# A change to a kernel

A Trainium2 kernel in Tile for eight cores. Each change is traced through the code before it is run; then its result is given, and at the end why.

## The inputs

From the reference program:

~~~python
kernel_name = 'mk_conv_seq_d2_conv_nhwc256_95fdbd'
~~~

The reference program's inputs, by name, type and shape, before any split over the cores:

~~~text
x: bfloat16 [4, 64, 256, 256]
L0_conv_z: bfloat16 [1, 256, 33]
L0_conv_Xw1: bfloat16 [33, 64]
L0_conv_Xb1: bfloat16 [64]
L0_conv_Xw2: bfloat16 [64, 64]
L0_conv_Xb2: bfloat16 [64]
L0_conv_Xw3: bfloat16 [64, 64]
L0_conv_Xb3: bfloat16 [64]
L0_conv_Xwo: bfloat16 [64, 64]
L0_conv_Xfreq: bfloat16 [1, 64]
L0_conv_Yw1: bfloat16 [33, 64]
L0_conv_Yb1: bfloat16 [64]
L0_conv_Yw2: bfloat16 [64, 64]
L0_conv_Yb2: bfloat16 [64]
L0_conv_Yw3: bfloat16 [64, 64]
L0_conv_Yb3: bfloat16 [64]
L0_conv_Ywo: bfloat16 [64, 64]
L0_conv_Yfreq: bfloat16 [1, 64]
L0_conv_bias: bfloat16 [64]
~~~

## The kernel

This version passes the check below.

~~~python
import math
import numpy as np
import ml_dtypes
import concourse.bass as bass
from concourse import mybir
from concourse.libnrt import PhysicalAddress, get_dma_mask_from_physical, logical_to_physical_core_id
BF = mybir.dt.bfloat16
F32 = mybir.dt.float32
ALU = mybir.AluOpType
ACT = mybir.ActivationFunctionType
POOL = mybir.EngineType.Pool
B, C, H, W = 4, 64, 256, 256
NCH = 8
NSAMP = -(-B * H * W // 9)
OFF = [4 * b % 9 for b in range(B)]
PW = 1160
IX = 136
MAGIC = 12582912.0
ROWS = 4096
def input_shard_spec():
    ax = ("core_a", "core_b", "hbm")
    return {
        "L0_conv_Xwo": (None, ax),
        "L0_conv_Ywo": (None, ax),
    }
def few(mask, n=4):
    bits = [i for i in range(32) if mask >> i & 1][:n]
    return sum(1 << i for i in bits)
def _decay_table():
    t = np.linspace(0.0, 1.0, 256).astype(np.float32)
    deltas = np.linspace(math.log(0.01) / 1.5, math.log(0.01) / 0.3, 64).astype(np.float32)
    d = np.exp(-t[None, :] * np.abs(deltas)[:, None]).astype(np.float32)
    tab = np.zeros((8, 16, 256), np.float32)
    for r in range(8):
        tab[r, 0:8] = d[8 * r:8 * r + 8] / 512.0
        tab[r, 8:16] = d[8 * r:8 * r + 8]
    return tab.reshape(128, 256)
def rev(ap, start, n):
    return bass.AP(ap.tensor, ap.offset + start, [list(ap.ap[0]), [-1, n]])
def kernel(tc, ins, outs):
    nc = tc.nc
    out = outs[0]
    x = ins["x"]
    L = lambda n: ins["L0_conv_" + n]
    dec_d = nc.inline_tensor(_decay_table(), name="decay_tab")
    idb_d = nc.inline_tensor(np.eye(128, dtype=np.float32).astype(ml_dtypes.bfloat16), name="ident_b")
    idf_np = np.zeros((128, 4, 64), np.float32)
    idf_np[0:64, 0] = idf_np[64:128, 0] = np.eye(64)
    idf_np[0:64, 1] = idf_np[0:64, 2] = 1.5 * np.eye(64)
    idf_np[0:64, 3] = 0.01 * np.eye(64)
    idf_d = nc.inline_tensor(idf_np.reshape(128, 256), name="ident_f")
    yd = [nc.dram_tensor(f"yd{b}", [NCH, H * W], BF) for b in range(B)]
    pid = nc.sync.partition_id()
    keep = tc.sbuf_pool(name="keep", bufs=1)
    keepp = keep.__enter__()
    X = [keepp.tile([128, ROWS], BF, name=f"X{b}") for b in range(B)]
    O = X
    Xr = [keepp.tile([128, ROWS], BF, name=f"Xr{b}") for b in range(B)]
    BD = keepp.tile([128, 128], BF, name="BD")
    BR = keepp.tile([128, 128], BF, name="BR")
    nb = keepp.tile([128, 1], F32, name="nb")
    psA = tc.psum_pool(name="psA", bufs=2)
    psa = psA.__enter__()
    convc = tc.sbuf_pool(name="conv", bufs=1)
    cp = convc.__enter__()
    xs = [cp.tile([128, NCH, 2, 256], BF, name=f"xs{b}") for b in range(B)]
    A = [cp.tile([128, 2, PW], BF, name=f"A{c}") for c in range(NCH)]
    TX = [cp.tile([128, 256], BF, name=f"TX{c}") for c in range(NCH)]
    TY = [cp.tile([128, 424], BF, name=f"TY{c}") for c in range(NCH)]
    XS = cp.tile([128, 9, NCH, 32], BF, name="XS")
    Cs = cp.tile([128, 8, NCH, 36], BF, name="Cs")
    Z = cp.tile([128, 9, NCH, 36], BF, name="Z")
    idx = cp.tile([128, 432], BF, name="idx")
    idb = idx[:, IX:IX + 128]
    bcol = cp.tile([128, 1], BF, name="bcol")
    bcolf = cp.tile([128, 1], F32, name="bcolf")
    idf = cp.tile([128, 4, 64], F32, name="idf")
    z_sb = cp.tile([128, 2, 33], BF, name="z_sb")
    zT = cp.tile([33, 256], F32, name="zT")
    W1b = cp.tile([33, 128], BF, name="W1b")
    W1 = cp.tile([33, 128], F32, name="W1")
    W23b = cp.tile([128, 2, 64], BF, name="W23b")
    WOb = cp.tile([128, 8], BF, name="WOb")
    W2 = cp.tile([128, 128], F32, name="W2")
    W3 = cp.tile([128, 128], F32, name="W3")
    WO = cp.tile([128, 16], F32, name="WO")
    brow = cp.tile([1, 3, 128], BF, name="brow")
    ones1 = cp.tile([1, 128], BF, name="ones1")
    browf = cp.tile([1, 3, 128], F32, name="browf")
    ones1f = cp.tile([1, 256], F32, name="ones1f")
    frow = cp.tile([1, 128], BF, name="frow")
    fqB = cp.tile([128, 128], F32, name="fqB")
    biasb = cp.tile([1, 8], BF, name="biasb")
    biasc = cp.tile([128, 8], F32, name="biasc")
    dec = cp.tile([16, 256], F32, name="dec")
    hrev = cp.tile([16, 512], BF, name="hrev")
    G = cp.tile([128, 65], F32, name="G")
    Gall = cp.tile([128, 8, 65], F32, name="Gall")
    ones64 = cp.tile([64, 128], F32, name="ones64")
    sched = tc.manual_schedule()
    sched.__enter__()
    sy, sc, gp = nc.sync, nc.scalar, nc.gpsimd
    zd = L("z") if len(L("z").shape) == 2 else L("z")[0]
    def load_x(b, h):
        src = x[b, bass.ds(pid * NCH + 4 * h, 4)].rearrange("c (k p) w -> p (c k) w", p=128)
        sy.dma_start(out=xs[b][:, 4 * h:4 * h + 4], in_=src)
    def load_rows(b):
        for q in range(2):
            src = x[b, :, bass.ds(pid * 32 + 16 * q, 16), :].rearrange("c r w -> c (r w)")
            sy.dma_start(out=Xr[b][64 * q:64 * q + 64, :], in_=src)
    nc.vector.memset(ones1[:], 1.0)
    nc.vector.memset(ones1f[:], 1.0)
    sc.dma_start(out=idb, in_=idb_d[:, :])
    sy.dma_start(out=z_sb[:], in_=zd.rearrange("(a p) e -> p a e", p=128))
    gp.dma_start(out=frow[0:1, 0:64], in_=L("Xfreq")[:, :])
    gp.dma_start(out=frow[0:1, 64:128], in_=L("Yfreq")[:, :])
    sc.dma_start(out=W1b[:, 0:64], in_=L("Xw1")[:, :])
    sy.dma_start(out=W1b[:, 64:128], in_=L("Yw1")[:, :])
    for k, n in enumerate("XY"):
        sc.dma_start(out=brow[0:1, 0, 64 * k:64 * k + 64], in_=L(f"{n}b1")[None, :])
    warm = cp.tile([1, 8], F32, name="warm")
    nc.scalar.activation(warm[:], ones1[0:1, 0:8], ACT.Sin)
    for l in range(1, 3):
        for k, n in enumerate("XY"):
            gp.dma_start(out=brow[0:1, l, 64 * k:64 * k + 64], in_=L(f"{n}b{l + 1}")[None, :])
    load_x(0, 0)
    for k, n in enumerate("XY"):
        sy.dma_start(out=W23b[64 * k:64 * k + 64, 0, :], in_=L(n + "w2")[:, :])
    load_x(1, 0)
    for k, n in enumerate("XY"):
        sy.dma_start(out=W23b[64 * k:64 * k + 64, 1, :], in_=L(n + "w3")[:, :])
    load_x(2, 0)
    for k, n in enumerate("XY"):
        sy.dma_start(out=WOb[64 * k:64 * k + 64, :], in_=L(n + "wo")[:, :])
    sy.dma_start(out=dec[:], in_=dec_d[bass.ds(pid * 16, 16), :])
    sy.dma_start(out=biasb[:], in_=L("bias")[bass.ds(pid * NCH, NCH)][None, :])
    load_x(3, 0)
    nc.vector.memset(W2[:], 0.0)
    nc.vector.memset(W3[:], 0.0)
    nc.vector.memset(WO[:], 0.0)
    gp.memset(idx[:, 0:IX], 0.0)
    gp.memset(idx[:, IX + 128:432], 0.0)
    gp.memset(hrev[:, 256:512], 0.0)
    gp.memset(XS[:, :, :, 29:32], 0.0)
    gp.memset(XS[:, 4:9, :, 0], 0.0)
    for c in range(NCH):
        gp.memset(TY[c][:, 0:8], 0.0)
        gp.memset(TY[c][:, 264:424], 0.0)
        for k in range(2):
            a = A[c][:, k, :]
            gp.memset(bass.AP(a.tensor, a.offset + 256, [list(a.ap[0]), [288, 4], [1, 40]]), 0.0)
    gp.memset(Z[:, 8, :, :], 1.0)
    gp.memset(ones64[:], 1.0)
    gp.memset(BD[:], 0.0)
    gp.memset(BR[:], 0.0)
    with tc.sbuf_pool(name="mlp", bufs=2) as mp:
        pz = psa.tile([33, 256], BF, name="pz", tag="m")
        for a in range(2):
            nc.tensor.transpose(pz[:, 128 * a:128 * a + 128], z_sb[:, a, :], idb)
        nc.vector.tensor_copy(zT[:], pz[:])
        pf = psa.tile([128, 128], F32, name="pf", tag="c")
        nc.tensor.matmul(pf[:], ones1[:], frow[:], start=True, stop=True)
        nc.vector.tensor_scalar(fqB[:], pf[:], 1.0 / (2.0 * math.pi), None, ALU.mult)
        nc.vector.tensor_tensor(W1[:], W1b[:], fqB[0:33, :], ALU.mult)
        pms = [psa.tile([128, 256], F32, name="pm", tag=t) for t in ("s1", "s2", "c")]
        def scaled_bias(l):
            nc.vector.tensor_tensor(browf[:, l, :], brow[:, l, :], fqB[0:1, :], ALU.mult)
            nc.tensor.matmul(pms[l][:], browf[0:1, l, :], ones1f[:], start=True, stop=False)
        scaled_bias(0)
        def widen(l):
            for k in range(2):
                p = slice(64 * k, 64 * k + 64)
                if l < 2:
                    nc.vector.tensor_tensor((W2, W3)[l][p, p], W23b[p, l, :], fqB[p, p], ALU.mult)
                else:
                    nc.vector.tensor_copy(WO[p, 8 * k:8 * k + 8], WOb[p, :])
        hprev = [zT[:, 0:128], zT[:, 128:256]]
        for l, Wl in enumerate((W1, W2, W3)):
            hn = []
            for f in range(2):
                nc.tensor.matmul(pms[l][:, 128 * f:128 * f + 128], Wl[:], hprev[f], start=False, stop=(f == 1))
            for f in range(2):
                pm = pms[l][:, 128 * f:128 * f + 128]
                t = mp.tile([128, 128], F32, name="t", tag=f"t{f}")
                nf = mp.tile([128, 128], F32, name="nf", tag=f"nf{f}")
                h = mp.tile([128, 128], F32, name="h", tag=f"h{f}")
                nc.vector.tensor_scalar(t[:], pm, MAGIC, None, ALU.add)
                nc.vector.scalar_tensor_tensor(nf[:], t[:], MAGIC, pm, ALU.subtract, ALU.subtract)
                nc.scalar.activation(h[:], nf[:], ACT.Sin, scale=-6.283185)
                hn.append(h[:])
            if l < 2:
                scaled_bias(l + 1)
            hprev = hn
            widen(l)
        po = psa.tile([16, 256], F32, name="po", tag="m")
        for f in range(2):
            nc.tensor.matmul(po[:, 128 * f:128 * f + 128], WO[:], hprev[f], start=True, stop=True)
        nc.vector.tensor_tensor(rev(hrev[:, :], 255, 256), po[:], dec[:], ALU.mult)
    def strip_src(row):
        s = hrev[row:row + 1, :]
        return bass.AP(s.tensor, s.offset, [list(s.ap[0]), [1, 128], [1, 256]])
    def strips(c):
        sy.dma_start(out=TX[c][:], in_=strip_src(c))
        gp.dma_start(out=TY[c][:, 8:264], in_=strip_src(8 + c))
    load_x(0, 1)
    strips(0)
    strips(1)
    for c in range(2, 5):
        load_x(c - 1, 1)
        strips(c)
    for c in range(5, NCH):
        strips(c)
    sc.dma_start(out=bcol[0:64, :], in_=L("bias")[:, None])
    sc.dma_start(out=bcol[64:128, :], in_=L("bias")[:, None])
    for b in range(B):
        load_rows(b)
    sc.dma_start(out=idf[:], in_=idf_d[:, :].rearrange("p (a s) -> p a s", a=4))
    pb = psa.tile([128, 8], F32, name="pb", tag="m")
    nc.tensor.matmul(pb[:], ones1[:], biasb[:], start=True, stop=True)
    nc.vector.tensor_copy(biasc[:], pb[:])
    gp.tensor_copy(bcolf[:], bcol[:])
    def sampled_x(h):
        for t in range(3):
            px = psa.tile([128, 3, 4, 32], F32, name="px", tag="c")
            for u in range(3):
                s = 3 * t + u
                i0 = 0 if s < 4 else 1
                for hc in range(2):
                    for b in range(B):
                        j = IX + (2 * s) % 9 - OFF[b] - 128 * hc
                        xv = xs[b][:, 4 * h, hc, :]
                        src = bass.AP(xv.tensor, xv.offset + s + 252 - 9 * i0, [list(xv.ap[0]), [512, 4], [-9, 29 - i0]])
                        nc.tensor.matmul(px[32 * b:32 * b + 32, u, :, i0:29], idx[:, j:j + 280:9], src, start=(hc == 0), stop=(hc == 1))
            bb = biasc[:, 4 * h:4 * h + 4]
            for s0, s1, i0 in ((3 * t, min(3 * t + 3, 4), 0), (max(3 * t, 4), 3 * t + 3, 1)):
                if s1 <= s0:
                    continue
                bv = bass.AP(bb.tensor, bb.offset, [list(bb.ap[0]), [0, s1 - s0], [1, 4], [0, 29 - i0]])
                nc.vector.tensor_tensor(XS[:, s0:s1, 4 * h:4 * h + 4, i0:29], px[:, s0 - 3 * t:s1 - 3 * t, :, i0:29], bv, ALU.mult)
    def stage1(c, b):
        p1 = psa.tile([128, 2, 256], F32, name="p1", tag=("s1", "s2")[b % 2])
        for wc in range(2):
            nc.tensor.matmul(p1[:, wc, :], xs[b][:, c, 0, 128 * wc:128 * wc + 128], rev(TX[c][:, :], 255, 256), start=True, stop=False)
            nc.tensor.matmul(p1[:, wc, 128:256], xs[b][:, c, 1, 128 * wc:128 * wc + 128], rev(TX[c][:, :], 255, 128), start=False, stop=True)
        o = 288 * b + OFF[b]
        if b % 2:
            nc.vector.tensor_copy(A[c][:, :, o:o + 256], p1[:])
        else:
            nc.scalar.copy(A[c][:, :, o:o + 256], p1[:])
    def sampled(c):
        pc = psa.tile([128, 8, 36], F32, name="pc", tag="c")
        for t in range(3):
            n = (16, 4)[t == 2]
            for k in range(3):
                for g in range(4):
                    s, m0 = (8, 32 * g) if t == 2 else (4 * t + g, 0)
                    r = (2 * s) % 9
                    if k < 2:
                        j = 8 + 3 - s + 128 * k
                        lhs = TY[c][:, j:j + 280:9]
                        av = A[c][:, k, :]
                        src = bass.AP(av.tensor, av.offset + r + 9 * m0, [list(av.ap[0]), [9 * n, 8], [9, n]])
                    else:
                        lhs = XS[:, s, c, :]
                        src = idx[:, IX + m0:IX + m0 + 8 * n].rearrange("p (d j) -> p d j", d=8)
                    nc.tensor.matmul(pc[32 * g:32 * g + 32, :, 16 * t:16 * t + n], lhs, src, start=(k == 0), stop=(k == 2))
        if c % 2:
            nc.vector.tensor_copy(Cs[:, :, c, :], pc[:])
        else:
            nc.scalar.copy(Cs[:, :, c, :], pc[:])
    sampled_x(0)
    pwm = psa.tile([128, 256], F32, name="pwm", tag="m")
    for _ in range(6):
        nc.tensor.matmul(pwm[:], idb, idx[:, 0:256], start=True, stop=True)
    for c in range(NCH):
        for b in range(B):
            stage1(c, b)
        if c == 3:
            sampled_x(1)
        if c % 2 == 0 and c > 0:
            sampled(c - 2)
            sampled(c - 1)
    sampled(NCH - 2)
    sampled(NCH - 1)
    nc.scalar.activation(warm[:], ones1[0:1, 0:8], ACT.Sqrt)
    images = iter([(b, c) for b in range(B) for c in range(NCH)])
    done = [0] * B
    sent = [False] * B
    pair = [None]
    def bulk(n=1, act=None):
        for _ in range(n):
            b, c = next(images)
            on_act = (c % 2 == 0) if act is None else act
            p2 = psa.tile([128, 2, 256], F32, name="p2", tag=("s1", "s2")[c % 2])
            o = 288 * b + OFF[b]
            for e in range(2):
                nc.tensor.matmul(p2[:, e, :], A[c][:, 0, o + 128 * e:o + 128 * e + 128], rev(TY[c][:, :], 8 + 255, 256), start=True, stop=False)
                nc.tensor.matmul(p2[:, e, 128:256], A[c][:, 1, o + 128 * e:o + 128 * e + 128], rev(TY[c][:, :], 8 + 255, 128), start=False, stop=True)
            if c % 2 == 0:
                pair[0] = yp.tile([128, 2, 2, 256], BF, name="y", tag="y")
            y = pair[0]
            (nc.scalar.copy if on_act else nc.vector.tensor_copy)(y[:, c % 2], p2[:])
            if c % 2:
                dst = yd[b][c - 1:c + 1].rearrange("c (e p w) -> p (c e) w", e=2, w=256)
                sy.dma_start(out=dst, in_=y[:].rearrange("p c e w -> p (c e) w"))
            done[b] += 1
    def apply(b):
        for k in range(8):
            pa = psa.tile([128, 512], F32, name="pa", tag=("s1", "s2")[k % 2])
            f = slice(512 * k, 512 * k + 512)
            nc.tensor.matmul(pa[:], BR[:], Xr[b][:, f], start=True, stop=False)
            nc.tensor.matmul(pa[:], BD[:], X[b][:, f], start=False, stop=True)
            o = O[b][:, 512 * k:512 * k + 512]
            if k % 2 == 0:
                nc.scalar.activation(o, pa[:], ACT.Identity, bias=nb[:])
            else:
                nc.vector.tensor_scalar(o, pa[:], nb[:], None, ALU.add)
    ov = out.rearrange("b c h w -> b c (h w)")
    def store_piece(r, b, tile, f0, f1):
        dst = ov[b, :, 2 * r * ROWS:2 * (r + 1) * ROWS].rearrange("c (q f) -> q c f", q=2)[:, :, f0:f1]
        sy.dma_start(out=dst, in_=tile[:, f0:f1])
    def store(b):
        for h in range(2):
            store_piece(0, b, O[b], 2048 * h, 2048 * h + 2048)
    yp_c = tc.sbuf_pool(name="yp", bufs=4)
    yp = yp_c.__enter__()
    np_c = tc.sbuf_pool(name="nsp", bufs=2)
    npl = np_c.__enter__()
    with tc.collective(replica_groups=[list(range(8))], shared_outs=[Z[:], Gall[:]] + [t[:] for t in X], sems=6) as cc:
        inc = cc.remote_dma_broadcast_einops(Z[:, 0:8], Cs[:], remote_sem=cc.sems[0], rearrange="R p S c j -> S p R c j")
        cc.wait_inc(cc.sems[0], inc, acquire=[Z[:]])
        def send_bulk(b):
            sent[b] = True
            i = cc.remote_dma_broadcast_einops(X[b][:], yd[b][:, :], remote_sem=cc.sems[2 + b], rearrange="R c (S q f) -> S (q R c) f", sizes={"q": 2, "f": ROWS})
            cc.wait_inc(cc.sems[2 + b], i, acquire=[X[b][:]])
        bulk(8)
        pg = psa.tile([128, 72], F32, name="pg", tag="c")
        for j in range(36):
            nc.tensor.matmul(pg[64 * (j % 2):64 * (j % 2) + 64, :], Z[:, 0:8, :, j].rearrange("p r c -> p (r c)"), Z[:, 0:9, :, j].rearrange("p r c -> p (r c)"), start=(j < 2), stop=(j >= 34))
        nc.scalar.copy(G[:], pg[:, 0:65])
        inc = cc.remote_dma_broadcast_einops(Gall[:], G[:], remote_sem=cc.sems[1], repeat="R p f -> S p R f")
        cc.wait_inc(cc.sems[1], inc, acquire=[Gall[:]])
        bulk(8)
        send_bulk(0)
        I64, I15, I15x2, I001 = idf[0:64, 0, :], idf[0:64, 1, :], idf[0:64, 1:3, :].rearrange("p a f -> p (a f)"), idf[0:64, 3, :]
        def fill(n=1):
            bulk(n, act=False)
            for b in range(1, B):
                if done[b] == 8 and not sent[b]:
                    send_bulk(b)
        def small(name, shape):
            return npl.tile(shape, F32, name=name, tag=name)
        def product(name, P, R, n=64):
            t = psa.tile([64, n], F32, name=name, tag="m")
            nc.tensor.matmul(t[:], I15, R, start=True, stop=False)
            nc.tensor.matmul(t[:], P, R, start=False, stop=True)
            return t
        gr = small("gr", [128, 65])
        nc.vector.tensor_reduce(gr[:], Gall[:].rearrange("p r f -> p f r"), mybir.AxisListType.X, ALU.add)
        pgs = psa.tile([64, 65], F32, name="pgs", tag="m")
        nc.tensor.matmul(pgs[:], idf[:, 0, :], gr[:], start=True, stop=True)
        cov = small("cov", [64, 64])
        nc.vector.scalar_tensor_tensor(cov[:], pgs[:, 0:64], 1.0 / NSAMP, I001, ALU.mult, ALU.add)
        Zc = small("Zc0", [64, 65])
        nc.scalar.mul(Zc[:, 64:65], pgs[:, 64:65], 1.0 / NSAMP)
        nc.scalar.copy(Zc[:, 0:64], I64)
        sq = small("sq", [64, 64])
        rss = small("rss", [64, 1])
        nc.vector.scalar_tensor_tensor(sq[:], cov[:], 1.0, cov[:], ALU.mult, ALU.mult, accum_out=rss[:])
        pc2 = psa.tile([64, 64], F32, name="pc2", tag="m")
        nc.tensor.matmul(pc2[:], cov[:], cov[:], start=True, stop=True)
        pn = psa.tile([128, 1], F32, name="pn", tag="c")
        nc.tensor.matmul(pn[:], ones64[:], rss[:], start=True, stop=True)
        nrm = small("nrm", [128, 2])
        inv = small("inv", [128, 2])
        C2 = small("C2", [64, 64])
        C3 = small("C3", [64, 64])
        nc.scalar.activation(nrm[:, 0:1], pn[:], ACT.Sqrt)
        nc.scalar.copy(C2[:], pc2[:])
        nc.vector.reciprocal(inv[:, 0:1], nrm[:, 0:1])
        pc3 = psa.tile([64, 64], F32, name="pc3", tag="m")
        nc.tensor.matmul(pc3[:], cov[:], C2[:], start=True, stop=True)
        a = inv[0:64, 0:1]
        ch = small("ch", [64, 64])
        nc.vector.tensor_scalar(ch[:], cov[:], -1.125, None, ALU.mult)
        P0 = small("P0", [64, 64])
        nc.vector.tensor_scalar(P0[:], cov[:], a, -0.5, ALU.mult, ALU.mult)
        nc.vector.tensor_scalar(C3[:], pc3[:], a, -0.125, ALU.mult, ALU.mult)
        nc.vector.scalar_tensor_tensor(C3[:], C2[:], 0.75, C3[:], ALU.mult, ALU.add)
        nc.vector.scalar_tensor_tensor(C3[:], C3[:], a, ch[:], ALU.mult, ALU.add)
        P = small("P1", [64, 64])
        nc.vector.tensor_scalar(P[:], C3[:], a, None, ALU.mult)
        fill(2)
        nc.scalar.activation(nrm[:, 1:2], nrm[:, 0:1], ACT.Sqrt)
        nc.vector.reciprocal(inv[:, 1:2], nrm[:, 1:2])
        pz0 = product("pz0", P0[:], Zc[:], 65)
        Zc = small("Zc1", [64, 65])
        nc.vector.tensor_copy(Zc[:], pz0[:])
        for it in range(1, 4):
            pS = product("pS", P[:], P[:])
            S = small(f"S{it}", [64, 64])
            nc.scalar.copy(S[:], pS[:])
            fill()
            pP = product("pP", P[:], S[:])
            Pn = small(f"P{it + 1}", [64, 2, 64])
            if it < 3:
                nc.scalar.copy(Pn[:, 0, :], pP[:])
            else:
                pv = pP[:]
                nc.scalar.copy(Pn[:], bass.AP(pv.tensor, pv.offset, [list(pv.ap[0]), [0, 2], [1, 64]]))
            pZ = product("pZ", P[:], Zc[:], 65)
            Zc = small(f"Zc{it + 1}", [64, 65])
            nc.vector.tensor_copy(Zc[:], pZ[:])
            if it < 3:
                fill()
            P = Pn[:, 0, :]
        pD = psa.tile([128, 65], F32, name="pD", tag="m")
        nc.tensor.matmul(pD[:], I15x2, Zc[:], start=True, stop=False)
        nc.tensor.matmul(pD[:], Pn[:].rearrange("p a f -> p (a f)"), Zc[:], start=False, stop=True)
        nc.vector.tensor_scalar(BD[0:64, 0:64], pD[0:64, 0:64], inv[0:64, 1:2], None, ALU.mult)
        nc.vector.tensor_scalar(BD[64:128, 64:128], pD[64:128, 0:64], inv[64:128, 1:2], None, ALU.mult)
        nc.scalar.mul(BR[0:64, 0:64], BD[0:64, 0:64], bcolf[0:64, :])
        nc.scalar.mul(BR[64:128, 64:128], BD[64:128, 64:128], bcolf[64:128, :])
        nc.vector.tensor_scalar(nb[:], pD[:, 64:65], inv[:, 1:2], -1.0, ALU.mult, ALU.mult)
        apply(0)
        with tc.If(pid == 0):
            store(0)
        for b in range(B):
            bulk(8 - done[b])
            if not sent[b]:
                send_bulk(b)
        apply(1)
    np_c.__exit__(None, None, None)
    yp_c.__exit__(None, None, None)
    convc.__exit__(None, None, None)
    apply(2)
    apply(3)
    with tc.If(pid == 0):
        for b in range(1, B):
            store(b)
    sched.__exit__(None, None, None)
    with tc.sbuf_pool(name="slots", bufs=1) as slp:
        slot = [[slp.tile([128, ROWS], BF, name=f"sl{k}_{b}") for b in range(B)] for k in range(4)]
        slot += [[nc.dram_tensor(f"sd{k}_{b}", [128, ROWS], BF) for b in range(B)] for k in range(3)]
        def gather(pairs):
            outs_ = [slot[k][b][:] for _, k in pairs for b in range(B)]
            with tc.collective(replica_groups=[list(range(8))], shared_outs=outs_, sems=len(outs_)) as g:
                for arm in tc.SwitchCoreId([POOL], n=256):
                    base = arm.logical - arm.logical % 8
                    rank = arm.logical % 8
                    phys = [logical_to_physical_core_id(base + r, arm.node_id_4, trn_type="TRN2") for r in range(8)]
                    dpa = PhysicalAddress.from_phys(phys[0])
                    mask = [few(get_dma_mask_from_physical(phys[r], phys[0]), 8) for r in range(8)]
                    mine = [k for r, k in pairs if r == rank]
                    for n_, (r, k) in enumerate(pairs):
                        if r != rank:
                            continue
                        for b in range(B):
                            g.remote_dma(slot[k][b][:], O[b][:], remote_sem=g.sems[n_ * B + b], pid=dpa.pnc, routing_id=dpa.rid, dma_engine_mask=mask[r])
                    if not mine:
                        g.wait_entry_barrier(synchronizes=[nb[:]])
                    if rank == 0:
                        for n_, (r, k) in enumerate(pairs):
                            for b in range(B):
                                g.wait_inc(g.sems[n_ * B + b], bin(mask[r]).count("1"), acquire=[slot[k][b][:]])
            with tc.If(pid == 0):
                near = [(r, k, b) for b in range(B) for r, k in pairs if r < 4]
                far = [(r, k, b) for b in range(B) for r, k in pairs if r >= 4]
                while near or far:
                    for group in (near, far):
                        if group:
                            r, k, b = group.pop(0)
                            store_piece(r, b, slot[k][b], 0, ROWS)
        gather([(1, 0), (2, 1), (3, 2), (4, 3), (5, 4), (6, 5), (7, 6)])
    psA.__exit__(None, None, None)
    keep.__exit__(None, None, None)
~~~

## The check

Each version is built for the chip and then run in the instruction-level simulator with its race detector on. The run must end, and the outputs must be finite and agree with the reference within bounds. A version can fail by a data race, a semaphore race, a deadlock, NaN or inf, wrong values, a read of memory that it has not written, or a refusal by the build. The simulator fills memory that was never written with NaN and refuses most reads of bytes that still belong to an earlier tile. Tile gives a tile its slot at its first write; tiles of one tag take their slots in the order in which the code first writes them, while other ready work may be reordered; a deadlock over slots is found when the kernel is built.

## Change 1, to the kernel above

~~~diff
--- before.py
+++ after.py
@@ -23,9 +23,6 @@
         "L0_conv_Xwo": (None, ax),
         "L0_conv_Ywo": (None, ax),
     }
-def few(mask, n=4):
-    bits = [i for i in range(32) if mask >> i & 1][:n]
-    return sum(1 << i for i in bits)
 def _decay_table():
     t = np.linspace(0.0, 1.0, 256).astype(np.float32)
     deltas = np.linspace(math.log(0.01) / 1.5, math.log(0.01) / 0.3, 64).astype(np.float32)
@@ -55,10 +52,13 @@
     keepp = keep.__enter__()
     X = [keepp.tile([128, ROWS], BF, name=f"X{b}") for b in range(B)]
     O = X
-    Xr = [keepp.tile([128, ROWS], BF, name=f"Xr{b}") for b in range(B)]
+    Xr = {b: keepp.tile([128, ROWS], BF, name=f"Xr{b}") for b in (2, 3)}
+    early = [keepp.tile([128, ROWS], BF, name=f"early{k}") for k in range(4)]
     BD = keepp.tile([128, 128], BF, name="BD")
     BR = keepp.tile([128, 128], BF, name="BR")
     nb = keepp.tile([128, 1], F32, name="nb")
+    flag = keepp.tile([1, 8], F32, name="flag")
+    flags = [keepp.tile([1, 8, 8], F32, name=f"flags{k}") for k in range(4)]
     psA = tc.psum_pool(name="psA", bufs=2)
     psa = psA.__enter__()
     convc = tc.sbuf_pool(name="conv", bufs=1)
@@ -75,18 +75,18 @@
     bcol = cp.tile([128, 1], BF, name="bcol")
     bcolf = cp.tile([128, 1], F32, name="bcolf")
     idf = cp.tile([128, 4, 64], F32, name="idf")
-    z_sb = cp.tile([128, 2, 33], BF, name="z_sb")
-    zT = cp.tile([33, 256], F32, name="zT")
-    W1b = cp.tile([33, 128], BF, name="W1b")
-    W1 = cp.tile([33, 128], F32, name="W1")
+    z_sb = cp.tile([128, 2, 34], BF, name="z_sb")
+    zT = cp.tile([34, 256], F32, name="zT")
+    W1b = cp.tile([34, 128], BF, name="W1b")
+    W1 = cp.tile([34, 128], F32, name="W1")
     W23b = cp.tile([128, 2, 64], BF, name="W23b")
     WOb = cp.tile([128, 8], BF, name="WOb")
     W2 = cp.tile([128, 128], F32, name="W2")
     W3 = cp.tile([128, 128], F32, name="W3")
     WO = cp.tile([128, 16], F32, name="WO")
-    brow = cp.tile([1, 3, 128], BF, name="brow")
+    brow = cp.tile([1, 2, 128], BF, name="brow")
     ones1 = cp.tile([1, 128], BF, name="ones1")
-    browf = cp.tile([1, 3, 128], F32, name="browf")
+    browf = cp.tile([1, 2, 128], F32, name="browf")
     ones1f = cp.tile([1, 256], F32, name="ones1f")
     frow = cp.tile([1, 128], BF, name="frow")
     fqB = cp.tile([128, 128], F32, name="fqB")
@@ -108,21 +108,29 @@
         for q in range(2):
             src = x[b, :, bass.ds(pid * 32 + 16 * q, 16), :].rearrange("c r w -> c (r w)")
             sy.dma_start(out=Xr[b][64 * q:64 * q + 64, :], in_=src)
+    wz = cp.tile([128, 256], BF, name="wz")
+    nc.vector.memset(wz[:], 0.0)
     nc.vector.memset(ones1[:], 1.0)
+    def keep_warm(n):
+        t = psa.tile([128, 256], F32, name="wt", tag="m")
+        for _ in range(n):
+            nc.tensor.matmul(t[:], wz[:, 0:128], wz[:], start=True, stop=True)
     nc.vector.memset(ones1f[:], 1.0)
+    nc.vector.memset(z_sb[:, :, 33], 1.0)
+    gp.memset(flag[:], 0.0)
     sc.dma_start(out=idb, in_=idb_d[:, :])
-    sy.dma_start(out=z_sb[:], in_=zd.rearrange("(a p) e -> p a e", p=128))
+    sy.dma_start(out=z_sb[:, :, 0:33], in_=zd.rearrange("(a p) e -> p a e", p=128))
     gp.dma_start(out=frow[0:1, 0:64], in_=L("Xfreq")[:, :])
     gp.dma_start(out=frow[0:1, 64:128], in_=L("Yfreq")[:, :])
-    sc.dma_start(out=W1b[:, 0:64], in_=L("Xw1")[:, :])
-    sy.dma_start(out=W1b[:, 64:128], in_=L("Yw1")[:, :])
+    sc.dma_start(out=W1b[0:33, 0:64], in_=L("Xw1")[:, :])
+    sy.dma_start(out=W1b[0:33, 64:128], in_=L("Yw1")[:, :])
     for k, n in enumerate("XY"):
-        sc.dma_start(out=brow[0:1, 0, 64 * k:64 * k + 64], in_=L(f"{n}b1")[None, :])
+        sc.dma_start(out=W1b[33:34, 64 * k:64 * k + 64], in_=L(f"{n}b1")[None, :])
     warm = cp.tile([1, 8], F32, name="warm")
     nc.scalar.activation(warm[:], ones1[0:1, 0:8], ACT.Sin)
     for l in range(1, 3):
         for k, n in enumerate("XY"):
-            gp.dma_start(out=brow[0:1, l, 64 * k:64 * k + 64], in_=L(f"{n}b{l + 1}")[None, :])
+            gp.dma_start(out=brow[0:1, l - 1, 64 * k:64 * k + 64], in_=L(f"{n}b{l + 1}")[None, :])
     load_x(0, 0)
     for k, n in enumerate("XY"):
         sy.dma_start(out=W23b[64 * k:64 * k + 64, 0, :], in_=L(n + "w2")[:, :])
@@ -154,19 +162,20 @@
     gp.memset(BD[:], 0.0)
     gp.memset(BR[:], 0.0)
     with tc.sbuf_pool(name="mlp", bufs=2) as mp:
-        pz = psa.tile([33, 256], BF, name="pz", tag="m")
+        keep_warm(10)
+        pz = psa.tile([34, 256], BF, name="pz", tag="m")
         for a in range(2):
             nc.tensor.transpose(pz[:, 128 * a:128 * a + 128], z_sb[:, a, :], idb)
         nc.vector.tensor_copy(zT[:], pz[:])
         pf = psa.tile([128, 128], F32, name="pf", tag="c")
         nc.tensor.matmul(pf[:], ones1[:], frow[:], start=True, stop=True)
         nc.vector.tensor_scalar(fqB[:], pf[:], 1.0 / (2.0 * math.pi), None, ALU.mult)
-        nc.vector.tensor_tensor(W1[:], W1b[:], fqB[0:33, :], ALU.mult)
+        nc.vector.tensor_tensor(W1[:], W1b[:], fqB[0:34, :], ALU.mult)
         pms = [psa.tile([128, 256], F32, name="pm", tag=t) for t in ("s1", "s2", "c")]
-        def scaled_bias(l):
-            nc.vector.tensor_tensor(browf[:, l, :], brow[:, l, :], fqB[0:1, :], ALU.mult)
-            nc.tensor.matmul(pms[l][:], browf[0:1, l, :], ones1f[:], start=True, stop=False)
-        scaled_bias(0)
+        fb = fqB[0:1, :]
+        fv = bass.AP(fb.tensor, fb.offset, [list(fb.ap[0]), [0, 2], [1, 128]])
+        nc.vector.tensor_tensor(browf[:], brow[:], fv, ALU.mult)
+        keep_warm(4)
         def widen(l):
             for k in range(2):
                 p = slice(64 * k, 64 * k + 64)
@@ -178,7 +187,7 @@
         for l, Wl in enumerate((W1, W2, W3)):
             hn = []
             for f in range(2):
-                nc.tensor.matmul(pms[l][:, 128 * f:128 * f + 128], Wl[:], hprev[f], start=False, stop=(f == 1))
+                nc.tensor.matmul(pms[l][:, 128 * f:128 * f + 128], Wl[:], hprev[f], start=(l == 0), stop=(l == 0 or f == 1))
             for f in range(2):
                 pm = pms[l][:, 128 * f:128 * f + 128]
                 t = mp.tile([128, 128], F32, name="t", tag=f"t{f}")
@@ -189,7 +198,8 @@
                 nc.scalar.activation(h[:], nf[:], ACT.Sin, scale=-6.283185)
                 hn.append(h[:])
             if l < 2:
-                scaled_bias(l + 1)
+                nc.tensor.matmul(pms[l + 1][:], browf[0:1, l, :], ones1f[:], start=True, stop=False)
+            keep_warm(3 + 3 * (l == 2))
             hprev = hn
             widen(l)
         po = psa.tile([16, 256], F32, name="po", tag="m")
@@ -210,11 +220,11 @@
         strips(c)
     for c in range(5, NCH):
         strips(c)
-    sc.dma_start(out=bcol[0:64, :], in_=L("bias")[:, None])
-    sc.dma_start(out=bcol[64:128, :], in_=L("bias")[:, None])
-    for b in range(B):
+    sy.dma_start(out=bcol[0:64, :], in_=L("bias")[:, None])
+    sy.dma_start(out=bcol[64:128, :], in_=L("bias")[:, None])
+    for b in (2, 3):
         load_rows(b)
-    sc.dma_start(out=idf[:], in_=idf_d[:, :].rearrange("p (a s) -> p a s", a=4))
+    sy.dma_start(out=idf[:], in_=idf_d[:, :].rearrange("p (a s) -> p a s", a=4))
     pb = psa.tile([128, 8], F32, name="pb", tag="m")
     nc.tensor.matmul(pb[:], ones1[:], biasb[:], start=True, stop=True)
     nc.vector.tensor_copy(biasc[:], pb[:])
@@ -269,9 +279,7 @@
         else:
             nc.scalar.copy(Cs[:, :, c, :], pc[:])
     sampled_x(0)
-    pwm = psa.tile([128, 256], F32, name="pwm", tag="m")
-    for _ in range(6):
-        nc.tensor.matmul(pwm[:], idb, idx[:, 0:256], start=True, stop=True)
+    keep_warm(6)
     for c in range(NCH):
         for b in range(B):
             stage1(c, b)
@@ -283,33 +291,38 @@
     sampled(NCH - 2)
     sampled(NCH - 1)
     nc.scalar.activation(warm[:], ones1[0:1, 0:8], ACT.Sqrt)
-    images = iter([(b, c) for b in range(B) for c in range(NCH)])
-    done = [0] * B
-    sent = [False] * B
-    pair = [None]
-    def bulk(n=1, act=None):
-        for _ in range(n):
-            b, c = next(images)
-            on_act = (c % 2 == 0) if act is None else act
-            p2 = psa.tile([128, 2, 256], F32, name="p2", tag=("s1", "s2")[c % 2])
-            o = 288 * b + OFF[b]
-            for e in range(2):
-                nc.tensor.matmul(p2[:, e, :], A[c][:, 0, o + 128 * e:o + 128 * e + 128], rev(TY[c][:, :], 8 + 255, 256), start=True, stop=False)
-                nc.tensor.matmul(p2[:, e, 128:256], A[c][:, 1, o + 128 * e:o + 128 * e + 128], rev(TY[c][:, :], 8 + 255, 128), start=False, stop=True)
-            if c % 2 == 0:
-                pair[0] = yp.tile([128, 2, 2, 256], BF, name="y", tag="y")
-            y = pair[0]
-            (nc.scalar.copy if on_act else nc.vector.tensor_copy)(y[:, c % 2], p2[:])
-            if c % 2:
-                dst = yd[b][c - 1:c + 1].rearrange("c (e p w) -> p (c e) w", e=2, w=256)
-                sy.dma_start(out=dst, in_=y[:].rearrange("p c e w -> p (c e) w"))
-            done[b] += 1
+    todo = {b: list(range(NCH)) for b in range(B)}
+    pair = {}
+    def image(b, act, queue):
+        c = todo[b].pop(0)
+        count[0] += 1
+        p2 = psa.tile([128, 2, 256], F32, name="p2", tag=("s1", "s2")[count[0] % 2])
+        o = 288 * b + OFF[b]
+        for e in range(2):
+            nc.tensor.matmul(p2[:, e, :], A[c][:, 0, o + 128 * e:o + 128 * e + 128], rev(TY[c][:, :], 8 + 255, 256), start=True, stop=False)
+            nc.tensor.matmul(p2[:, e, 128:256], A[c][:, 1, o + 128 * e:o + 128 * e + 128], rev(TY[c][:, :], 8 + 255, 128), start=False, stop=True)
+        if c % 2 == 0:
+            pair[b] = yp.tile([128, 2, 2, 256], BF, name="y", tag="y")
+        y = pair[b]
+        if b < 2:
+            nc.vector.scalar_tensor_tensor(y[:, c % 2], xs[b][:, c], biasc[:, c:c + 1], p2[:], ALU.mult, ALU.add)
+        else:
+            (nc.scalar.copy if act else nc.vector.tensor_copy)(y[:, c % 2], p2[:])
+        if c % 2:
+            dst = yd[b][c - 1:c + 1].rearrange("c (e p w) -> p (c e) w", e=2, w=256)
+            queue.dma_start(out=dst, in_=y[:].rearrange("p c e w -> p (c e) w"))
+    count = [0]
+    def on_dve(queue=sy):
+        image(0 if todo[0] else 1, False, queue)
+    def on_act(queue=sy):
+        image(2 if todo[2] else 3, True, queue)
     def apply(b):
         for k in range(8):
             pa = psa.tile([128, 512], F32, name="pa", tag=("s1", "s2")[k % 2])
             f = slice(512 * k, 512 * k + 512)
-            nc.tensor.matmul(pa[:], BR[:], Xr[b][:, f], start=True, stop=False)
-            nc.tensor.matmul(pa[:], BD[:], X[b][:, f], start=False, stop=True)
+            if b >= 2:
+                nc.tensor.matmul(pa[:], BR[:], Xr[b][:, f], start=True, stop=False)
+            nc.tensor.matmul(pa[:], BD[:], X[b][:, f], start=(b < 2), stop=True)
             o = O[b][:, 512 * k:512 * k + 512]
             if k % 2 == 0:
                 nc.scalar.activation(o, pa[:], ACT.Identity, bias=nb[:])
@@ -322,32 +335,46 @@
     def store(b):
         for h in range(2):
             store_piece(0, b, O[b], 2048 * h, 2048 * h + 2048)
-    yp_c = tc.sbuf_pool(name="yp", bufs=4)
+    yp_c = tc.sbuf_pool(name="yp", bufs=5)
     yp = yp_c.__enter__()
     np_c = tc.sbuf_pool(name="nsp", bufs=2)
     npl = np_c.__enter__()
-    with tc.collective(replica_groups=[list(range(8))], shared_outs=[Z[:], Gall[:]] + [t[:] for t in X], sems=6) as cc:
+    with tc.collective(replica_groups=[list(range(8))], shared_outs=[Z[:], Gall[:], X[0][:], X[1][:]], sems=4) as cc:
         inc = cc.remote_dma_broadcast_einops(Z[:, 0:8], Cs[:], remote_sem=cc.sems[0], rearrange="R p S c j -> S p R c j")
         cc.wait_inc(cc.sems[0], inc, acquire=[Z[:]])
-        def send_bulk(b):
-            sent[b] = True
-            i = cc.remote_dma_broadcast_einops(X[b][:], yd[b][:, :], remote_sem=cc.sems[2 + b], rearrange="R c (S q f) -> S (q R c) f", sizes={"q": 2, "f": ROWS})
-            cc.wait_inc(cc.sems[2 + b], i, acquire=[X[b][:]])
-        bulk(8)
+        def send_bulk(h, b, sem):
+            i = h.remote_dma_broadcast_einops(X[b][:], yd[b][:, :], remote_sem=sem, rearrange="R c (S q f) -> S (q R c) f", sizes={"q": 2, "f": ROWS})
+            h.wait_inc(sem, i, acquire=[X[b][:]])
+        for _ in range(4):
+            on_dve()
+            on_act()
         pg = psa.tile([128, 72], F32, name="pg", tag="c")
         for j in range(36):
             nc.tensor.matmul(pg[64 * (j % 2):64 * (j % 2) + 64, :], Z[:, 0:8, :, j].rearrange("p r c -> p (r c)"), Z[:, 0:9, :, j].rearrange("p r c -> p (r c)"), start=(j < 2), stop=(j >= 34))
         nc.scalar.copy(G[:], pg[:, 0:65])
         inc = cc.remote_dma_broadcast_einops(Gall[:], G[:], remote_sem=cc.sems[1], repeat="R p f -> S p R f")
         cc.wait_inc(cc.sems[1], inc, acquire=[Gall[:]])
-        bulk(8)
-        send_bulk(0)
+        on_act()
+        on_dve()
+        on_act()
+        on_dve()
+        gr = npl.tile([128, 65], F32, name="gr", tag="gr")
+        nc.vector.tensor_reduce(gr[:], Gall[:].rearrange("p r f -> p f r"), mybir.AxisListType.X, ALU.add)
+        on_act()
+        on_act()
+        keep_warm(6)
         I64, I15, I15x2, I001 = idf[0:64, 0, :], idf[0:64, 1, :], idf[0:64, 1:3, :].rearrange("p a f -> p (a f)"), idf[0:64, 3, :]
         def fill(n=1):
-            bulk(n, act=False)
-            for b in range(1, B):
-                if done[b] == 8 and not sent[b]:
-                    send_bulk(b)
+            for _ in range(n):
+                if todo[0] or todo[1]:
+                    first = bool(todo[0])
+                    on_dve()
+                    if first and not todo[0]:
+                        send_bulk(cc, 0, cc.sems[2])
+                    if not todo[1]:
+                        send_bulk(cc, 1, cc.sems[3])
+                else:
+                    on_act()
         def small(name, shape):
             return npl.tile(shape, F32, name=name, tag=name)
         def product(name, P, R, n=64):
@@ -355,10 +382,9 @@
             nc.tensor.matmul(t[:], I15, R, start=True, stop=False)
             nc.tensor.matmul(t[:], P, R, start=False, stop=True)
             return t
-        gr = small("gr", [128, 65])
-        nc.vector.tensor_reduce(gr[:], Gall[:].rearrange("p r f -> p f r"), mybir.AxisListType.X, ALU.add)
         pgs = psa.tile([64, 65], F32, name="pgs", tag="m")
         nc.tensor.matmul(pgs[:], idf[:, 0, :], gr[:], start=True, stop=True)
+        keep_warm(4)
         cov = small("cov", [64, 64])
         nc.vector.scalar_tensor_tensor(cov[:], pgs[:, 0:64], 1.0 / NSAMP, I001, ALU.mult, ALU.add)
         Zc = small("Zc0", [64, 65])
@@ -371,6 +397,7 @@
         nc.tensor.matmul(pc2[:], cov[:], cov[:], start=True, stop=True)
         pn = psa.tile([128, 1], F32, name="pn", tag="c")
         nc.tensor.matmul(pn[:], ones64[:], rss[:], start=True, stop=True)
+        keep_warm(5)
         nrm = small("nrm", [128, 2])
         inv = small("inv", [128, 2])
         C2 = small("C2", [64, 64])
@@ -393,6 +420,10 @@
         fill(2)
         nc.scalar.activation(nrm[:, 1:2], nrm[:, 0:1], ACT.Sqrt)
         nc.vector.reciprocal(inv[:, 1:2], nrm[:, 1:2])
+        ib = small("ib", [128, 1])
+        ninv = small("ninv", [128, 1])
+        nc.vector.tensor_tensor(ib[:], inv[:, 1:2], bcolf[:], ALU.mult)
+        nc.vector.tensor_scalar(ninv[:], inv[:, 1:2], -1.0, None, ALU.mult)
         pz0 = product("pz0", P0[:], Zc[:], 65)
         Zc = small("Zc1", [64, 65])
         nc.vector.tensor_copy(Zc[:], pz0[:])
@@ -402,75 +433,91 @@
             nc.scalar.copy(S[:], pS[:])
             fill()
             pP = product("pP", P[:], S[:])
-            Pn = small(f"P{it + 1}", [64, 2, 64])
-            if it < 3:
-                nc.scalar.copy(Pn[:, 0, :], pP[:])
-            else:
-                pv = pP[:]
-                nc.scalar.copy(Pn[:], bass.AP(pv.tensor, pv.offset, [list(pv.ap[0]), [0, 2], [1, 64]]))
+            Pn = small(f"P{it + 1}", [64, 64])
+            nc.scalar.copy(Pn[:], pP[:])
             pZ = product("pZ", P[:], Zc[:], 65)
             Zc = small(f"Zc{it + 1}", [64, 65])
             nc.vector.tensor_copy(Zc[:], pZ[:])
             if it < 3:
                 fill()
-            P = Pn[:, 0, :]
-        pD = psa.tile([128, 65], F32, name="pD", tag="m")
-        nc.tensor.matmul(pD[:], I15x2, Zc[:], start=True, stop=False)
-        nc.tensor.matmul(pD[:], Pn[:].rearrange("p a f -> p (a f)"), Zc[:], start=False, stop=True)
-        nc.vector.tensor_scalar(BD[0:64, 0:64], pD[0:64, 0:64], inv[0:64, 1:2], None, ALU.mult)
-        nc.vector.tensor_scalar(BD[64:128, 64:128], pD[64:128, 0:64], inv[64:128, 1:2], None, ALU.mult)
-        nc.scalar.mul(BR[0:64, 0:64], BD[0:64, 0:64], bcolf[0:64, :])
-        nc.scalar.mul(BR[64:128, 64:128], BD[64:128, 64:128], bcolf[64:128, :])
-        nc.vector.tensor_scalar(nb[:], pD[:, 64:65], inv[:, 1:2], -1.0, ALU.mult, ALU.mult)
-        apply(0)
+            P = Pn
+        halves = []
+        for h in range(2):
+            p = slice(64 * h, 64 * h + 64)
+            pD = psa.tile([128, 65], F32, name="pD", tag="m")
+            nc.tensor.matmul(pD[p, :], I15, Zc[:], start=True, stop=False)
+            nc.tensor.matmul(pD[p, :], P[:], Zc[:], start=False, stop=True)
+            halves.append((p, pD))
+        (p, q), (pD, qD) = [[h[i] for h in halves] for i in range(2)]
+        nc.vector.tensor_scalar(BD[p, p], pD[p, 0:64], inv[p, 1:2], None, ALU.mult)
+        nc.scalar.mul(BD[q, q], qD[q, 0:64], inv[q, 1:2])
+        nc.vector.tensor_scalar(nb[p, :], pD[p, 64:65], inv[p, 1:2], -1.0, ALU.mult, ALU.mult)
+        nc.scalar.mul(nb[q, :], qD[q, 64:65], ninv[q, :])
+        nc.vector.tensor_scalar(BR[p, p], pD[p, 0:64], ib[p, :], None, ALU.mult)
+        nc.scalar.mul(BR[q, q], qD[q, 0:64], ib[q, :])
+    groups = [list(range(8))]
+    def gather(k, moves):
+        tiles = [t[:] for _, _, t in moves]
+        with tc.collective(replica_groups=groups, shared_outs=tiles + [flags[k][:]], sems=len(tiles) + 1) as g:
+            for arm in tc.SwitchCoreId([POOL], n=256):
+                base = arm.logical - arm.logical % 8
+                rank = arm.logical % 8
+                phys = [logical_to_physical_core_id(base + r, arm.node_id_4, trn_type="TRN2") for r in range(8)]
+                dpa = PhysicalAddress.from_phys(phys[0])
+                mask = [get_dma_mask_from_physical(phys[r], phys[0]) for r in range(8)]
+                sends = 0
+                for n_, (r, b, t) in enumerate(moves):
+                    if r == rank:
+                        g.remote_dma(t[:], O[b][:], remote_sem=g.sems[n_], pid=dpa.pnc, routing_id=dpa.rid, dma_engine_mask=mask[r])
+                        sends += 1
+                if not sends:
+                    g.wait_entry_barrier(synchronizes=[nb[:]])
+                if rank == 0:
+                    for n_, (r, b, t) in enumerate(moves):
+                        g.wait_inc(g.sems[n_], bin(mask[r]).count("1"), acquire=[t[:]])
+            i = g.remote_dma_broadcast_einops(flags[k][:], flag[:], remote_sem=g.sems[len(tiles)], repeat="R p f -> S p R f")
+            g.wait_inc(g.sems[len(tiles)], i, acquire=[flags[k][:]])
+    def store_all(moves):
         with tc.If(pid == 0):
-            store(0)
-        for b in range(B):
-            bulk(8 - done[b])
-            if not sent[b]:
-                send_bulk(b)
-        apply(1)
+            for r, b, t in moves:
+                store_piece(r, b, t, 0, ROWS)
+    apply(0)
+    with tc.If(pid == 0):
+        store(0)
+    apply(1)
+    with tc.If(pid == 0):
+        store(1)
+    while todo[2] or todo[3]:
+        on_act(sc)
+        if todo[3]:
+            image(3 if not todo[2] else 2, False, sc)
+    sched.__exit__(None, None, None)
+    g0 = [(r, 0, early[r - 1]) for r in range(1, 5)]
+    gather(0, g0)
+    store_all(g0)
+    with tc.collective(replica_groups=groups, shared_outs=[X[2][:], X[3][:]], sems=2) as cc:
+        send_bulk(cc, 2, cc.sems[0])
+        send_bulk(cc, 3, cc.sems[1])
     np_c.__exit__(None, None, None)
     yp_c.__exit__(None, None, None)
     convc.__exit__(None, None, None)
-    apply(2)
-    apply(3)
-    with tc.If(pid == 0):
-        for b in range(1, B):
-            store(b)
-    sched.__exit__(None, None, None)
     with tc.sbuf_pool(name="slots", bufs=1) as slp:
-        slot = [[slp.tile([128, ROWS], BF, name=f"sl{k}_{b}") for b in range(B)] for k in range(4)]
-        slot += [[nc.dram_tensor(f"sd{k}_{b}", [128, ROWS], BF) for b in range(B)] for k in range(3)]
-        def gather(pairs):
-            outs_ = [slot[k][b][:] for _, k in pairs for b in range(B)]
-            with tc.collective(replica_groups=[list(range(8))], shared_outs=outs_, sems=len(outs_)) as g:
-                for arm in tc.SwitchCoreId([POOL], n=256):
-                    base = arm.logical - arm.logical % 8
-                    rank = arm.logical % 8
-                    phys = [logical_to_physical_core_id(base + r, arm.node_id_4, trn_type="TRN2") for r in range(8)]
-                    dpa = PhysicalAddress.from_phys(phys[0])
-                    mask = [few(get_dma_mask_from_physical(phys[r], phys[0]), 8) for r in range(8)]
-                    mine = [k for r, k in pairs if r == rank]
-                    for n_, (r, k) in enumerate(pairs):
-                        if r != rank:
-                            continue
-                        for b in range(B):
-                            g.remote_dma(slot[k][b][:], O[b][:], remote_sem=g.sems[n_ * B + b], pid=dpa.pnc, routing_id=dpa.rid, dma_engine_mask=mask[r])
-                    if not mine:
-                        g.wait_entry_barrier(synchronizes=[nb[:]])
-                    if rank == 0:
-                        for n_, (r, k) in enumerate(pairs):
-                            for b in range(B):
-                                g.wait_inc(g.sems[n_ * B + b], bin(mask[r]).count("1"), acquire=[slot[k][b][:]])
-            with tc.If(pid == 0):
-                near = [(r, k, b) for b in range(B) for r, k in pairs if r < 4]
-                far = [(r, k, b) for b in range(B) for r, k in pairs if r >= 4]
-                while near or far:
-                    for group in (near, far):
-                        if group:
-                            r, k, b = group.pop(0)
-                            store_piece(r, b, slot[k][b], 0, ROWS)
-        gather([(1, 0), (2, 1), (3, 2), (4, 3), (5, 4), (6, 5), (7, 6)])
+        slot = [slp.tile([128, ROWS], BF, name=f"slot{k}") for k in range(13)]
+        g1 = [(r, 0, slot[r - 5]) for r in range(5, 8)] + [(r, 1, slot[r + 2]) for r in range(1, 8)]
+        gather(1, g1)
+        apply(2)
+        apply(3)
+        store_all(g1[0:3])
+        with tc.If(pid == 0):
+            store(2)
+        store_all(g1[3:10])
+        with tc.If(pid == 0):
+            store(3)
+        g2 = [(r, 2, early[r - 1] if r < 5 else slot[r + 5]) for r in range(1, 8)]
+        gather(2, g2)
+        store_all(g2)
+        g3 = [(r, 3, slot[r - 1]) for r in range(1, 8)]
+        gather(3, g3)
+        store_all(g3)
     psA.__exit__(None, None, None)
     keep.__exit__(None, None, None)
~~~

### Trace

1. The hunks, in order.
   - `few` goes. Keep pool: `Xr` for images 2 and 3 only, four `early` tiles, `flag`, four `flags`.
   - MLP: a 34th row folds layer 1's bias into `W1b`/`zT`; `brow`/`browf` shrink to two rows; `wz` and `keep_warm` (PSUM tag "m") are added.
   - `bcol`, `idf` loads move to `sy`; `load_rows` covers 2 and 3.
   - `bulk` becomes `image`/`on_dve`/`on_act` with `todo` lists; images 0 and 1 add bias·x from `xs`.
   - `apply` drops the `BR` matmul for b < 2.
   - `yp` has 5 bufs; the first collective has 4 semaphores and shares `Z`, `Gall`, `X[0]`, `X[1]`.
   - `fill` sends 0 and 1; `gr` moves; `ib`, `ninv` are new; `pD` is split in two halves.
   - The tail has four gathers with `flags`, and a second collective for `X[2]`, `X[3]`.

2. MLP row 33. `nc.vector.memset(z_sb[:, :, 33], 1.0)` and the DMA to `z_sb[:, :, 0:33]` together fill all 34 columns. `W1b` rows 0:33 and 33:34 are each loaded for both 64-column halves. `W1 = W1b * fqB[0:34]` scales the bias as `scaled_bias(0)` did. Layer 0 uses `start=True` per half; the second clear touches bits only, and nothing accumulates there. The values hold.

3. Layers 2 and 3. `brow[.., l - 1, ..]` stores b2 at 0 and b3 at 1; `pms[l + 1]` takes `browf[0:1, l, :]`, so l=0 gives b2 to layer 2 and l=1 gives b3 to layer 3. The broadcast `fv` is [1, 2, 128], the shape of `browf`. Correct.

4. Do the warm tiles jam tag "m"? Each is written by PE and read by nobody, so it frees after its last matmul. With 2 slots, `pgs`, warm, `pc2`, warm, `pc3` alternate, and the readers of `pgs` (`cov`, `Zc0`) precede `pc2`. The split `pD`/`qD` needs both slots at once, and the last `pZ` was already copied to `Zc4`. No cycle. Tags m, c, s1, s2 at two banks each make 8 banks, as before.

5. The residual. `xs[b][:, c]` is [128, 2, 256] with row on the partition and half in dim 1, the layout of `p2`. `biasc[:, c:c+1]` is a per-partition fp32 scalar. Only one tensor input, `p2`, is in PSUM, which VectorE permits. For b < 2, skipping `BR` is then right, and `start=(b < 2)` opens the group.

6. Split `pD`. Output partitions 64:128 with lhsT on 0:64 select another column tile; the halves lie in separate banks. `BR = pD * inv * bcol` equals the former product, and `nb` uses `ninv` on ScalarE. Fine.

7. Now count the images of 0 and 1. `on_dve` takes `0 if todo[0] else 1`.
   - The loop `for _ in range(4)` gives 4: b0 holds c=4..7 still.
   - Two more `on_dve()` before `gr`: b0 has c=6,7 left.
   - `fill(2)`: first trip c=6; second trip c=7 empties `todo[0]`, and `first and not todo[0]` sends image 0 on `cc.sems[2]`.
   - Iteration 1: `fill()` after `S1`, `fill()` under `it < 3`: b1 c=0, 1.
   - Iteration 2: b1 c=2, 3.
   - Iteration 3: one fill only: b1 c=4.
   Total 13 of 16; `todo[1] == [5, 6, 7]`.

8. Is `todo[1]` drained later? The only later loop is `while todo[2] or todo[3]`, which calls `on_act` (image 2 or 3) and `image(3 if not todo[2] else 2, ...)`. Neither names image 1. The removed block `bulk(8 - done[b])` with `if not sent[b]: send_bulk(b)` was what finished leftovers, and it has no successor for image 1.

9. Does anything else fill `X[1]`? `send_bulk(cc, 1, cc.sems[3])` sits under `if not todo[1]`, which never holds. The second collective sends only 2 and 3. The shared_outs entry names `X[1]` as a target but moves no bytes. No core sends, so no peer's data arrives either. `X[1]` sits in `keep`, the outermost pool, whose bytes no earlier tile held.

10. `apply(1)` then runs `nc.tensor.matmul(pa[:], BD[:], X[b][:, f], start=(b < 2), stop=True)` with b=1, k=0, reading columns 0:512 of a tile that nothing wrote. Its own writes to `O[1]` follow the matmul. The read is of never-written bytes on every core and every schedule, and the values are NaN fill.

11. Space, since sums are near the limit. In bytes per partition with 32-byte rounding: keep 83520 (X 32768, Xr 16384, early 32768, rest 1600); conv 109696; `yp` 5 × 2048 = 10240; `nsp` 5216 per copy, 10432 with two slots for every tag. Total 213888 against 224 − 16 = 208 KiB = 212992, which the Trainium skill gives only as approximate usable space. Without rounding the sum is 212990. Reserving one slot for tags used once gives 208672. The pool's exact rounding and reservation are not printed, so a refusal is possible but not established.

12. `y` slots: at most two pairs are open (one of 0/1, one of 2/3) plus those in flight, within 5. The half pair of image 1 (c=4) is written and never sent, which holds one slot at most until its release. No jam.

13. Tail. The slots of the final pool hold 13 × 8192 = 106496 beside 83520, which fits. `g2` reuses `early` and takes slots 10..12, which nothing used before, and `g3` reuses slots 0..6, after the stores of `g0` and `g1`; the `flags` exchange comes after rank 0's waits. The internal ordering of the collective is not printed, and no fault follows from the lines.

14. Weighing. Certain on all schedules: image 1's last three channels are never made, its broadcast never issued, and `apply(1)` reads unwritten `X[1]`. A space refusal at build would come earlier but rests on unseen allocator detail. The forecast is a failure by a read of never-written memory at `apply(1)`.

Verdict before the run: it reads memory that it has not written, or goes out of bounds (chance of passing: 4 in 100).

### Result

The version was refused by the build.

~~~text
ValueError: Not enough space for pool "nsp" with 10.1875 kb per partition, max_allocated=0 in MemoryType.SB. There was 9.15625 kb per partition left
Pool allocated at kernel.py:400
~~~

## Trying a fix

Step 11: pool "nsp" asks 10.1875 kb, its 10432 bytes at bufs=2, against 9.15625 kb left. Every nsp tag is allocated once, so bufs=1 halves the request without sharing a slot. Steps 7 to 10 hold too, so image 1 is finished before the collective closes.

~~~diff
--- before.py
+++ after.py
@@ -338,5 +338,5 @@
     yp_c = tc.sbuf_pool(name="yp", bufs=5)
     yp = yp_c.__enter__()
-    np_c = tc.sbuf_pool(name="nsp", bufs=2)
+    np_c = tc.sbuf_pool(name="nsp", bufs=1)
     npl = np_c.__enter__()
     with tc.collective(replica_groups=[list(range(8))], shared_outs=[Z[:], Gall[:], X[0][:], X[1][:]], sems=4) as cc:
@@ -456,4 +456,5 @@
         nc.vector.tensor_scalar(BR[p, p], pD[p, 0:64], ib[p, :], None, ALU.mult)
         nc.scalar.mul(BR[q, q], qD[q, 0:64], ib[q, :])
+        fill(len(todo[1]))
     groups = [list(range(8))]
     def gather(k, moves):
~~~

The pool needs 5216 bytes, about 5.09 kb, against 9.15625 kb left. The added call makes channels 5, 6 and 7 of image 1, and its third trip sends X[1] once on cc.sems[3] before apply(1). Tags s1, s2 and y are freed by earlier readers. The remaining risk is the tail: the order of the flags exchange against gathers, and masks without few, which the build refusal left untested. Chance of passing: 77 in 100.

The patched version passed the check.

The run confirms that the space fault is cured: `bufs=1` drops only slots that no tag used. It also confirms that the finished image 1 passes with the tail. The two hunks were not run apart, and nothing was run on a chip. The added `fill(len(todo[1]))` puts three images in a row before `apply(0)`, outside the gaps between products. By the code, more `fill` calls earlier would also do. Bare `on_dve()` calls send nothing: three more of them before `fill(2)` would empty `todo[0]` outside `fill`, and image 0 would never be sent.

## Why change 1 failed

A pool must fit in the space left when it is opened, and every tag reserves `bufs` slots, used or not. That follows from the message read with the tile shapes. Before the change `nsp` was larger, 11840 bytes, but `keep` was 17440 bytes smaller and `yp` had one buffer of 2048 bytes less.

The second rule comes from the code and concerns a fault that the build never reached: naming a tile in `shared_outs` moves no bytes, so a tile that nothing else writes is filled only if a send into it is issued. The removed `bulk(8 - done[b])` with its `send_bulk(b)` gave that for every image not yet sent.

On a chip. The build refuses this version, so no program exists and nothing reaches a chip.

The trace in hindsight. Step 11 had the sum, 213888 against 212992, and then set it aside: "a refusal is possible but not established". The excess of 896 bytes already counted against the full 208 KiB. The readings that made it fit, without rounding or with one slot for tags used once, are the ones that the refusal rules out. Taking "approximate" as slack helped nothing, since the space implied by the refusal is 212832, lower still by 160 bytes that no printed line explains.

Step 14 then ranked a read at run time above a refusal that comes before any run.

Steps 7 to 10 recount correctly: 4 + 2 + 2 + 5 = 13 images, `todo[1] == [5, 6, 7]`, and `X[1]` is never sent. No run showed that fault alone. The patched version lacks it: 13 + 3 = 16, and the third added image triggers the send.

To carry over. When a change adds long-lived tiles and buffers near the SBUF limit, sum every open pool with 32-byte padding and `bufs` slots for every tag; a sum above 208 KiB is a refusal and comes before any run-time fault. The space here ended 160 bytes below 208 KiB, so a sum just under that figure may be refused too.
